# A change to a kernel

A Trainium2 kernel in raw Bass. Each change is traced through the code before it is run; then its result is given, and at the end why.

## The inputs

The reference program's inputs, by name, type and shape:

~~~text
L0_attn_x: float32 [4, 512, 512]
L0_attn_Wq: float32 [512, 512]
L0_attn_bq: float32 [512]
L0_attn_Wk: float32 [512, 512]
L0_attn_bk: float32 [512]
L0_attn_Wv: float32 [512, 512]
L0_attn_bv: float32 [512]
L0_attn_Wo: float32 [512, 512]
L0_attn_bo: float32 [512]
L0_ffn_gate_cp: float32 [8134]
L0_ffn_up_cp: float32 [8134]
L0_ffn_down_cp: float32 [8134]
~~~

## The kernel

This version passes the check below. Parts that the changes do not touch are left out, as marked.

~~~python
import math
from contextlib import ExitStack
import numpy as np
import concourse.bass as bass
from concourse import mybir
F32 = mybir.dt.float32
F32R = mybir.dt.float32r
F16 = mybir.dt.float16
BF16 = mybir.dt.bfloat16
U8 = mybir.dt.uint8
U32 = mybir.dt.uint32
ALU = mybir.AluOpType
ACT = mybir.ActivationFunctionType
AX_X = mybir.AxisListType.X
P = 128
B, S, D = 4, 512, 512
H, HD = 16, 32
# ... lines 18 to 20 left out
QT = S // P
# ... lines 22 to 25 left out
NG = INTER // P
ZR = P // 2
MOM = 20
# ... lines 29 to 32 left out
CHUNKS = 1 + NG // 4
ROLES = 3
ST_UNITS = 3
# ... lines 36 to 41 left out
RING = 8
EDGE = 3 * HD
ROWS = EDGE + 2
# ... lines 45 to 55 left out
def tile_rows():
    t, seg = grid()
    phase = (t - seg).reshape(INTER, D)[:, 0]
    order = np.argsort(-phase, kind="stable").reshape(NG, P)
# ... lines 60 to 63 left out
def blend_shifted(at, step):
    out = np.zeros((4, 4, len(at)))
    for m in range(4):
        for d in range(m + 1):
            out[:, d] += CATMULL[:, m, None] * math.comb(m, d) * at ** (m - d) * step**d
# ... lines 69 to 78 left out
def weight_plan():
# ... lines 80 to 82 left out
    index = np.zeros((CHUNKS, P, 4, 512), np.int64)
    tap = np.arange(-1, 3)[:, None]
    block = np.arange(D)[None, :] * INTER + np.arange(NG)[:, None] * P
    for e in range(2):
        for n in range(NG):
            s = seg[block[n]] + e
            poly = blend_shifted(t[block[n] + P // 2] - s, SCALE * delta)
            for d in range(4):
                row = e * ZR + 4 * n + d
                factor[0, row] = poly[:, d]
                index[0, row] = s[None] + tap
    t2, seg2, rows = t.reshape(INTER, D), seg.reshape(INTER, D), tile_rows()
    for g in range(NG):
        of, cols = 1 + g // 4, slice(g % 4 * P, (g % 4 + 1) * P)
        first = seg2[rows[g], 0]
        for p, (lo, hi) in enumerate(pieces(g)):
# ... lines 99 to 103 left out
            at = t2[rows[g], 0] + mid * delta - s
            poly = blend_shifted(at, SCALE * delta)
            for d in range(4):
                factor[of, 4 * p + d, :, cols] = poly[:, d]
                index[of, 4 * p + d, :, cols] = s[None] + tap
        for r, h in enumerate(windows(g)):
            if h < D:
                s = seg2[rows[g], h]
                factor[of, MOM + r, :, cols] = blend(t2[rows[g], h] - s)
                index[of, MOM + r, :, cols] = s[None] + tap
    factor[1:, ZR:] = factor[1:, :ZR]
    index[1:, ZR:] = index[1:, :ZR]
    return factor, np.clip(index, 0, N_CTRL - 1)
# ... lines 117 to 125 left out
BM_PAIRS = [(m, c) for m, chunks in enumerate(((0, 1, 2), (1, 2, 3), (3,))) for c in chunks]
BM_COLS = len(BM_PAIRS) * 2 * P
BD_COLS = NG * 2 * P
def shape_constants():
    t, seg = grid()
    rows = tile_rows()
    factor, _ = weight_plan()
# ... lines 133 to 145 left out
    key = np.arange(S)
    dist = np.broadcast_to((key - (S - 1)).astype(np.float32), (P, S)).copy()
    dist[(key[None, :] - (S - P)) > np.arange(P)[:, None]] = MASKED
    head = np.arange(P)[:, None] % HPC + HPC * np.arange(KC)
    scale = HD**-0.5 * 2.0 ** (8.0 / H * (head + 1))
    moments = bm.transpose(2, 0, 1, 3).reshape(P, BM_COLS)
    pieces_of = bd.reshape(NG, 2, P, P).transpose(2, 0, 1, 3).reshape(P, BD_COLS)
    zeros = np.zeros((P, 2 * B * (XT_ROWS - D) * S // P), np.float32)
    return {"c_basis": factor, "c_phase": np.concatenate([moments, pieces_of, zeros], axis=1),
            "c_mask": mask.reshape(P, -1).view(np.uint32), "c_dist": dist, "c_ident": np.eye(P, dtype=np.float32), "c_scale": scale.astype(np.float32)}
def control_windows(points):
    _, index = weight_plan()
    out = np.empty(index.shape, points[0].dtype)
    out[0] = points[2][index[0]]
    for e in range(2):
        rows = slice(e * ZR, (e + 1) * ZR)
        out[1:, rows] = points[e][index[1:, rows]]
# ... lines 163 to 165 left out
def later(b):
    return not isinstance(b, int) or b > 0
def rows_of(ap, index):
    if isinstance(index, int):
        return ap[index]
    return ap[bass.ds(index, 1)].rearrange("a p n -> (a p) n")
def build_kernel(nc, x, wq, wk, wv, wo, bq, bk, bv, bo, cpts, c_factor, c_bases, c_mask, c_dist, c_ident, c_scale,
                 out):
    bases_d = nc.dram_tensor("bases_scratch", (P, BM_COLS + BD_COLS), F32, kind="Internal").ap()
    moment_d = bases_d[:, 0:BM_COLS]
    piece_d = bases_d[:, BM_COLS:]
    c_zero = c_bases[:, BM_COLS + BD_COLS:]
    xt_d = nc.dram_tensor("xt_scratch", (B * 2, XT_ROWS, S), F32, kind="Internal").ap()
    mom_d = nc.dram_tensor("moment_scratch", (B * 2, NG, MOM, S), F32, kind="Internal").ap()
    mid_d = nc.dram_tensor("mid_scratch", (B * QT, P, D), F32, kind="Internal").ap()
    x_t = x.rearrange("b (t p) d -> (b t) p d", p=P)
    out_t = out.rearrange("b (t p) d -> (b t) p d", p=P)
    with ExitStack() as outer:
        def sems(ctx, *names):
            return [ctx.enter_context(nc.semaphore(n)) for n in names]
        psum = [outer.enter_context(nc.psum_tensor(f"bank{i}", [P, 512], F32)) for i in range(8)]
# ... lines 187 to 196 left out
        xt_room = outer.enter_context(nc.sbuf_tensor("xt_room", [P, 2, KC, S], F32R))
        v_room = outer.enter_context(nc.sbuf_tensor("v_room", [P, QT, D], F32))
        mask = v_room[:].rearrange("p a n -> p (a n)").bitcast(U8).rearrange("p (g n) -> p g n", g=NG)
        res_st = sems(outer, *[f"res_st{t}" for t in range(QT)])
        xt_st, pad_st, bases_st, mask_ld, bme_ld = sems(outer, "xt_st", "pad_st", "bases_st", "mask_ld", "bme_ld")
        chunk_ld = sems(outer, *[f"chunk_ld{c}" for c in range(CHUNKS)])
        stored = (res_st, xt_st)
        def load_early(act):
            act.dma_start(mask.bitcast(U32).rearrange("p g n -> p (g n)"), c_mask).then_inc(mask_ld, 16)
            for c in range(2):
                act.dma_start(factor[c][:], c_factor[c]).then_inc(chunk_ld[c], 16)
                act.dma_start(taps[c][:], cpts[c]).then_inc(chunk_ld[c], 16)
# ... lines 209 to 224 stand in the diff
         12: [("c", 1)]}
SPLITS = {13: [(0, 0)], 14: [(0, 1)], 1: [(0, 2)], 2: [(0, 3)], 5: [(1, 0)], 6: [(1, 1)], 7: [(1, 2), (1, 3)]}
def slope(h):
    return 2.0 ** (-8.0 / H * (h + 1))
def place(key, s):
    kind, n = key
    if s < HALF:
        return -1 if kind == "o" or key in (("c", 2), ("c", 3)) else 0
    return 1 if kind in "xv" or (kind in "qk" and n == 0) else 0
def steps_keys(steps, before=True):
    return [key for s in steps for key in UNITS.get(s, []) + TURNS.get(s, []) if before or place(key, s) == 0]
W_PIECES = 8
STACK = 16 * 4
# ... lines 238 to 247 stand in the diff
    if not later(b) and key in PJ_FIRST:
        return 0, PJ_FIRST.index(key)
    n = body.index(key)
    if key in CARRIED and isinstance(b, int) and b == B - 1:
        n = at_end.index(key)
# ... lines 253 to 261 stand in the diff
        return None
    if s - n >= 0:
        return b, s - n
    return (b - 1, s - n + H) if later(b) else None
def active(table, s, carry):
    return [key for key in table.get(s, []) if carry or place(key, s) == 0]
def attention(nc, sems, psum, w_room, v_room, xt_room, stored, load_early, lay_out, weights, bq, bk, bv,
              c_dist, c_ident, c_scale, x_t, xt_d, mid_d):
    with ExitStack() as ctx:
        sb = lambda n, s, dt: ctx.enter_context(nc.sbuf_tensor(n, s, dt))
        w_hi, w_lo = w_room[:, 0], w_room[:, 1]
        dist = sb("dist", [P, S], F32)
        ident = sb("ident", [P, P], F32)
# ... lines 275 to 283 left out
        qk_full = sb("qk_full", [P, S], F32)
        parts = sb("parts", [P, 2, 2, 2, S], F32R)
        q_stack = sb("q_stack", [ROWS, RING, S], F32R)
        k_stack = sb("k_stack", [ROWS, RING, S], F32R)
        spill = sb("spill", [P, S], F32)
# ... lines 289 to 293 left out
        varp = sb("varp", [P, QT], F32)
        rstd = sb("rstd", [P, QT], F32)
        minus_half = sb("minus_half", [P, QT], F32)
        row_max = sb("row_max", [P, 2, QT], F32)
        shift = sb("shift", [QT, 1], F32)
        max_rows = sb("max_rows", [QT, 2, P], F32R)
        inv_sum = sb("inv_sum", [P, 2, QT], F32)
        work = sb("work", [P, 2 * 2 * PROBS], F32)
        probs = work[:, 0:2 * PROBS].rearrange("p (s n) -> p s n", s=2)
        probs16 = work[:, 2 * PROBS:4 * PROBS].bitcast(F16).rearrange("p (s e n) -> p s e n", s=2, e=2)
        at = 3 * 2 * D
# ... lines 305 to 315 stand in the diff
        res_st, xt_st = stored
        (ident_ld, const_ld, dist_ld, wh_ready, wl_ready, wl_pool, small_set,
         pj_full, ln_stats, ln_mv, ln_var, rstd_ready, xn_ready, xh_ready,
         full_ready, ql_ready, v_rest, v_mid, vh_ready, v_done, s_full, t_done, max_full, max_read, st_full, p_ready,
         hi_ready, lo_ready, av_full, av_read, ctx_ready, ch_ready, edge_set, edge_ld, edges, shift_ld) = sems(
            ctx, "ident_ld", "const_ld", "dist_ld", "wh_ready", "wl_ready", "wl_pool", "small_set", "pj_full", "ln_stats", "ln_mv",
            "ln_var", "rstd_ready", "xn_ready", "xh_ready", "full_ready", "ql_ready", "v_rest", "v_mid",
            "vh_ready", "v_done", "s_full", "t_done", "max_full", "max_read", "st_full", "p_ready",
            "p_hi_ready", "p_lo_ready", "av_full", "av_read", "ctx_ready", "ch_ready", "edge_set", "edge_ld", "edges",
            "shift_ld")
        block = ctx.enter_context(nc.Block())
# ... lines 327 to 330 left out
        def _(pe):
            def turn_x(b, t):
                bank, used = pj_use(("x", t), b)
                if later(b) or used:
                    pe.wait_ge(pj_free[bank], used)
                pe.wait_ge(xn_ready, QT * b + t + 1)
                if not later(b) and t == 0:
                    pe.wait_ge(ident_ld, 16)
                for c in range(KC):
                    mm = pe.transpose(pj_bank[bank][:, c * P:(c + 1) * P], x_in[:, t, c * P:(c + 1) * P],
                                      ident[:])
# ... lines 342 to 352 left out
            def project_qk(b, name, c, some=(0, 1, 2, 3)):
                bank, used = pj_use((name, c), b)
                m = "qk".index(name)
                if some[0] == 0:
                    pe.wait_ge(pj_free[bank], used)
                    if c == 0 and m == 0:
                        x_bank, x_used = pj_use(("x", QT - 1), b)
                        pe.wait_ge(pj_free[x_bank], x_used + 1)
                if not later(b) and c == 0:
                    pe.wait_ge(wl_ready, 2 * m + 2)
                cols = slice(c * P, (c + 1) * P)
                product(pj_bank[bank], [(w_hi[:, m, k, cols], w_lo[:, m, k, cols], xt_hi[:, k, :],
                                         xt_lo[:, k, :]) for k in range(KC)], some)
            def project_v(b, t, some=(0, 1, 2, 3)):
                bank, used = pj_use(("v", t), b)
                if some[0] == 0:
                    pe.wait_ge(pj_free[bank], used)
                    x_bank, x_used = pj_use(("x", t), b)
                    pe.wait_ge(pj_free[x_bank], x_used + 1)
                if not later(b) and t == 0 and some[0] == 0:
                    pe.wait_ge(wl_pool, 2)
                rows = slice(t * P, (t + 1) * P)
                product(pj_bank[bank], [(xt_hi[:, k, rows], xt_lo[:, k, rows], w_hi[:, 2, k, :],
                                         w_lo[:, 2, k, :]) for k in range(KC)], some)
            def scores(b, s, i):
                c, h = divmod(s, HPC)
                if h % 2 == 0 and i == 0:
                    for m in range(2):
# ... lines 381 to 394 stand in the diff
                    if not later(b) and s == 0:
                        pe.wait_ge(edges, 2)
                        pe.wait_ge(small_set, 5)
                    pe.wait_ge(max_ld[s % 2], 8 * H * b + 16 * (s // 2 + 1))
                if later(b) or g >= 2:
                    pe.wait_ge(p_ready, ST_UNITS * H * b + g - 1)
                bank, slot = st_bank[g % 2], s % RING
                if u == 2:
                    pe.matmul(bank[:, P:3 * P], k_stack[:, slot, 3 * P:], q_stack[:, slot, 2 * P:], start=True,
                              stop=False)
                    pe.matmul(bank[:, 2 * P:3 * P], ahead[:], ident16[:], start=False, stop=True)
                n = S - u * P
                pe.matmul(bank[:, 0:n], k_stack[:, slot, u * P:(u + 1) * P], q_stack[:, slot, u * P:], start=True,
                          stop=False)
                pe.matmul(bank[:, 0:P], ahead[:], ident16[:], start=False, stop=True).then_inc(st_full, 1)
            def weigh_values(b, s, i):
                if i == 0:
                    if later(b) or s >= 1:
                        pe.wait_ge(av_read, H * b + s)
                    if not later(b) and s == 0:
# ... lines 415 to 419 left out
                for j in range(i + 1):
                    block = slice(OFF[j] + (i - j) * P, OFF[j] + (i - j + 1) * P)
                    pe.matmul(av_bank[:, i * VALUES:(i + 1) * VALUES], probs16[:, s % 2, 0, block],
                              v_parts[:, j, s, :], start=(j == 0), stop=False)
                    mm = pe.matmul(av_bank[:, i * VALUES:i * VALUES + 2 + 2 * HD], probs16[:, s % 2, 1, block],
# ... lines 425 to 427 left out
            def turn_ctx(b, c):
                bank, used = pj_use(("c", c), b)
                pe.wait_ge(pj_free[bank], used)
                pe.wait_ge(ctx_ready, H * b + HPC * (c + 1))
                for q in range(QT):
                    mm = pe.transpose(pj_bank[bank][:, q * P:(q + 1) * P], ctx_sb[:, c % 2, q, :], ident[:])
                mm.then_inc(pj_full, 1)
            def project_out(b, q, some=(0, 1, 2, 3)):
                bank, used = pj_use(("o", q), b)
                if q == 0:
                    c_bank, c_used = pj_use(("c", max(some) if len(some) < KC else KC - 1), b)
                if some[0] == 0:
                    pe.wait_ge(pj_free[bank], used)
                if q == 0:
                    pe.wait_ge(pj_free[c_bank], c_used + 1)
                if some[0] == 0:
                    if q == 0:
                        if not later(b):
                            pe.wait_ge(wl_pool, 4)
                rows = slice(q * P, (q + 1) * P)
                product(pj_bank[bank], [(ctx_t[:, 0, c, rows], ctx_t[:, 1, c, rows],
                                         w_hi[:, 3, c, :], w_lo[:, 3, c, :]) for c in range(KC)], some)
            def unit(b, s, key, some=(0, 1, 2, 3)):
                of, (kind, n) = b + place(key, s), key
                if kind in "qk":
                    project_qk(of, kind, n, some)
                elif kind == "v":
                    project_v(of, n, some)
                else:
                    project_out(of, n, some)
# ... lines 458 to 471 stand in the diff
                for key in early:
                    unit(b, s, key, (0, 1))
                if own:
                    scores(b, s, 2)
                if crossed:
                    scores_t(*crossed, 1)
                if own:
                    scores(b, s, 3)
                for key in early:
                    unit(b, s, key, (2,))
                if crossed:
                    scores_t(*crossed, 2)
# ... lines 484 to 493 stand in the diff
                    (turn_x if key[0] == "x" else turn_ctx)(b + place(key, s), key[1])
            for t in range(QT):
                turn_x(0, t)
            project_qk(0, "q", 0)
            project_qk(0, "k", 0)
            for t in range(3):
                project_v(0, t)
            for s in range(HALF):
                step(0, s, False)
                if s == 0:
                    project_v(0, 3)
            with pe.Fori(1, B) as b:
                for s in range(HALF, H):
                    step(b - 1, s, True)
                for s in range(HALF):
                    step(b, s, True)
            for s in range(HALF, H + AV_LAG):
# ... lines 511 to 522 stand in the diff
            def norm_stats(b, tiles):
                for t in tiles:
                    dve.wait_ge(x_ld[t], 16 * b + 16)
                    dve.bn_stats(stats[:, t, :], x_in[:, t, :]).then_inc(ln_stats, 1)
                dve.wait_ge(ln_stats, QT * b + tiles[-1] + 1)
                dve.nop(nofuse=True)
                for t in tiles:
                    dve.bn_aggr(meanvar[:, t, :], stats[:, t, :]).then_inc(ln_mv, 1)
                dve.wait_ge(ln_mv, QT * b + tiles[-1] + 1)
                two = slice(tiles[0], tiles[-1] + 1)
                dve.tensor_scalar(varp[:, two], meanvar[:, two, 1], EPS, None, ALU.add).then_inc(ln_var, 1)
# ... lines 534 to 538 left out
            def x_low(b, t):
                bank, _ = pj_use(("x", t), b)
                rows = slice(t * P, (t + 1) * P)
                dve.wait_ge(xh_ready, QT * b + t + 1)
                if later(b) and t == 0:
                    dve.wait_ge(xt_st, 32 * b)
                dve.tensor_tensor(xt_lo[:, :, rows], pj_bank[bank][:, :].rearrange("p (c n) -> p c n", c=KC),
                                  xt_hi[:, :, rows].bitcast(F32), ALU.subtract).then_inc(pj_free[bank], 1)
            def v_take(b, t):
                bank, _ = pj_use(("v", t), b)
                dve.wait_ge(pj_full, pj_total(("v", t), b))
                if later(b) and t == 0:
                    dve.wait_ge(v_done, 2 * QT * b)
                dve.tensor_tensor(v_full[:, t, :], pj_bank[bank][:, :], bv_all[:], ALU.add
                                  ).then_inc(pj_free[bank], 1)
# ... lines 554 to 564 left out
            def bias_and_max(b, s, tiles):
                if (later(b) or s >= 2) and tiles[0] == 0:
                    dve.wait_ge(max_full, H * b + s - 1)
                if not later(b) and s == 0 and tiles[0] == 0:
                    dve.wait_ge(edges, 2)
                if (later(b) or s >= 1) and tiles[0] == 0:
                    dve.wait_ge(t_done, 64 * b + 4 * s)
                for i in tiles:
                    n = (i + 1) * P
                    at = (0, S, P, S)[i]
                    if i == 3:
                        dve.wait_ge(t_done, 64 * b + 4 * s + 2)
# ... lines 577 to 583 stand in the diff
                dve.wait_ge(av_full, H * b + s + 1)
                if later(b) or s >= 2:
                    dve.wait_ge(ctx_ready, H * b + s - 1)
                heads = av_bank[:, 0:QT * VALUES].rearrange("p (q n) -> p q n", q=QT)
                dve.reciprocal(inv_sum[:, s % 2, :], heads[:, :, 0])
                dve.tensor_reduce(ctx_tmp[:, s % 2], heads[:, :, 2:].rearrange("p q (t d) -> p q d t", t=3),
                                  AX_X, ALU.add).then_inc(av_read, 1)
                dve.wait_ge(av_read, H * b + s + 1)
                if h == 0 and (later(b) or c >= 2):
                    dve.wait_ge(pj_full, pj_total(("c", (c - 2) % KC), b if c >= 2 else b - 1))
                dve.tensor_tensor(ctx_sb[:, c % 2, :, h * HD:(h + 1) * HD], ctx_tmp[:, s % 2],
                                  inv_sum[:, s % 2, :].unsqueeze(2).broadcast_to([P, QT, HD]),
                                  ALU.mult).then_inc(ctx_ready, 1)
            def ctx_low(b, c):
                bank, _ = pj_use(("c", c), b)
                dve.wait_ge(ch_ready, KC * b + c + 1)
                dve.tensor_tensor(ctx_t[:, 1, c, :], pj_bank[bank][:, :], ctx_t[:, 0, c, :].bitcast(F32),
                                  ALU.subtract).then_inc(pj_free[bank], 1)
            def add_residual(b, q):
                bank, _ = pj_use(("o", q), b)
                dve.wait_ge(pj_full, pj_total(("o", q), b))
                dve.wait_ge(res_ld[q], 16 * b + 16)
                dve.tensor_tensor(x_in[:, q, :], pj_bank[bank][:, :], x_in[:, q, :], ALU.add
                                  ).then_inc(pj_free[bank], 1)
            def step(b, s, carry, carried):
                weighed = back(b, s, AV_LAG)
                last = (s - 1) % H
                before = b - 1 if s == 0 else b
                if s > H or (s == 0 and not later(b)):
                    units = turns = []
                else:
                    units = [(before + place(key, last), key) for key in active(UNITS, last, carried)]
                    turns = [(before + place(key, last), key) for key in active(TURNS, last, carried)]
                if s < H:
                    bias_and_max(b, s, (0, 1))
# ... lines 619 to 625 stand in the diff
                if s < H:
                    bias_and_max(b, s, (2, 3))
                if not later(b) and s == 0:
                    v_split(b, 0, 0)
                    v_split(b, 0, 1)
                if s == 4:
                    for of, (_, c) in turns:
                        ctx_low(of, c)
                if s == H + 1:
                    ctx_low(b, 2)
                if weighed:
                    normalize(*weighed)
                if carry and s == 9:
                    norm_apply(b + 1, 0)
                    norm_apply(b + 1, 1)
                if carry and s == 10:
                    norm_apply(b + 1, 2)
# ... lines 643 to 650 stand in the diff
                    norm_stats(b + 1, (2 * s - 16, 2 * s - 15))
                for half, t in SPLITS.get(s, []):
                    if s >= HALF:
                        if carry:
                            v_split(b + 1, half, t)
                    else:
                        v_split(b, half, t)
            def w_low(n):
                dve.wait_ge(wh_ready, n + 1)
                dve.tensor_tensor(w_piece(w_lo, n), w_raw[:, n % 3], w_piece(w_hi, n).bitcast(F32),
                                  ALU.subtract).then_inc(wl_ready, 1)
# ... lines 662 to 667 left out
            x_low(0, 0)
            x_low(0, 1)
            w_low(1)
            x_low(0, 2)
            x_low(0, 3)
# ... lines 673 to 679 left out
            dve.wait_ge(pj_free[bank], used + 1)
# ... lines 681 to 683 left out
            dve.tensor_scalar(ahead[:], dist[:, S - P:], -1e30, MASKED, ALU.is_lt, ALU.mult).then_inc(small_set, 1)
            dve.tensor_copy(ident16[:], ident[:]).then_inc(small_set, 1)
# ... lines 686 to 698 left out
            ctx_low(B - 1, KC - 1)
            for q in range(QT):
                add_residual(B - 1, q)
        @block.scalar
        def _(act):
            def x_high(b, t):
                bank, _ = pj_use(("x", t), b)
                act.wait_ge(pj_full, pj_total(("x", t), b))
                if later(b) and t == 0:
                    act.wait_ge(xt_st, 32 * b)
                act.copy(xt_hi[:, :, t * P:(t + 1) * P],
                         pj_bank[bank][:, :].rearrange("p (c n) -> p c n", c=KC)).then_inc(xh_ready, 1)
            def qk_high(b, name, c):
                m = "qk".index(name)
                bank, _ = pj_use((name, c), b)
                scale = q_scale[:, c:c + 1] if m == 0 else 1.0
                bias = b_scaled[:, c:c + 1] if m == 0 else b_qk[:, 1, c:c + 1]
                act.wait_ge(pj_full, pj_total((name, c), b))
                if later(b) or c > 0 or m > 0:
                    act.wait_ge(ql_ready, 8 * b + 2 * c + m)
                act.activation(qk_full[:], pj_bank[bank][:, :], ACT.Identity, bias=bias,
                               scale=scale).then_inc(full_ready, 1)
                if later(b) or c >= 2:
                    for half in range(2):
                        act.wait_ge(stacked[m][c % 2][half], 2 * STACK * b + STACK * (c // 2))
                act.activation(parts[:, c % 2, m, 0, :], pj_bank[bank][:, :], ACT.Identity, bias=bias,
                               scale=scale).then_inc(pj_free[bank], 1)
            def v_high(b, half, t):
                heads = slice(half * HALF, (half + 1) * HALF)
                if half == 0:
                    bank, used = pj_use(("v", t), b)
                    act.wait_ge(pj_free[bank], used + 1)
                if (later(b) or half) and t == 0:
                    if later(b):
                        act.wait_ge(av_full, H * (b - 1) + HALF * (half + 1))
                act.copy(v_parts[:, t, heads, 2:2 + HD],
                         v_full[:, t, :].rearrange("p (h d) -> p h d", h=H)[:, heads]).then_inc(vh_ready, 1)
            def take_max(b, s):
                act.wait_ge(max_full, H * b + s + 1)
                if not later(b) and s == 0:
# ... lines 739 to 755 stand in the diff
                                   ACT.Exp, scale=slope(s)).then_inc(p_ready, 1)
            def ctx_high(b, c):
                bank, _ = pj_use(("c", c), b)
                act.wait_ge(pj_full, pj_total(("c", c), b))
# ... lines 760 to 771 stand in the diff
                for key in active(TURNS, s, carry):
                    (x_high if key[0] == "x" else ctx_high)(b + place(key, s), key[1])
                for half, t in SPLITS.get((s + 1) % H, []) if s < H else []:
                    if s >= HALF - 1 and carry and half == 0:
                        v_high(b + 1, half, t)
                    elif s < HALF - 1:
                        v_high(b, half, t)
            def w_high(n):
                act.wait_ge(w_ld[n % 3], 16 * (n // 3 + 1))
                act.copy(w_piece(w_hi, n), w_raw[:, n % 3]).then_inc(wh_ready, 1)
            act.dma_start(ident[:], c_ident).then_inc(ident_ld, 16)
# ... lines 783 to 786 left out
            x_high(0, 2)
            x_high(0, 3)
            for n in range(2, 6):
                w_high(n)
            act.wait_ge(const_ld, 16 * 4)
            act.wait_ge(small_set, 3)
            qk_high(0, "q", 0)
            w_high(6)
            qk_high(0, "k", 0)
            w_high(7)
            for t in range(2):
# ... lines 798 to 803 stand in the diff
                for s in range(HALF):
                    step(b, s, True)
            for s in range(HALF, H + AV_LAG):
                step(B - 1, s, False)
                if s == H - 4:
                    act.wait_ge(pj_full, pj_total(("k", KC - 1), B - 1))
                    act.wait_ge(v_done, 2 * QT * B)
                    load_early(act)
                if s == H:
                    ctx_high(B - 1, 2)
            ctx_high(B - 1, KC - 1)
            act.activation(warm[:], ident[0:1, 0:1], ACT.Silu)
        @block.gpsimd
        def _(pool):
# ... lines 818 to 822 left out
            def qk_low(b, name, c):
                m = "qk".index(name)
                bank, used = pj_use((name, c), b)
                pool.wait_ge(pj_free[bank], used + 1)
# ... lines 827 to 832 left out
            def step(b, s, carry, carried):
                halved = back(b, s, HALVE_LAG)
                if carry and s in (9, 10):
# ... lines 836 to 838 left out
                if s < H and (s or later(b)):
                    for key in active(UNITS, (s - 1) % H, carried):
                        if key[0] in "qk":
                            qk_low(b + place(key, s - 1), *key)
            pool.memset(spill[EDGE:ROWS, 0:S], -1.0).then_inc(edge_set, 1)
# ... lines 844 to 849 left out
            edge = spill[EDGE:ROWS, 0:S].unsqueeze(1).broadcast_to([2, RING, S])
            pool.tensor_copy(k_stack[EDGE:ROWS, :, :], edge).then_inc(edges, 1)
            pool.tensor_scalar(q_stack[EDGE:ROWS, :, :], edge, 0.0, 1.0, ALU.mult, ALU.add).then_inc(edges, 1)
# ... lines 853 to 872 left out
        def _(sp):
            def load_x(b, t):
                sp.dma_start(x_in[:, t, :], rows_of(x_t, QT * b + t)).then_inc(x_ld[t], 16)
            def store_xt(b):
                bank, used = pj_use(("x", QT - 1), b)
                sp.wait_ge(pj_free[bank], used + 1)
# ... lines 879 to 882 left out
            def stack(b, c, half):
# ... lines 884 to 886 left out
                for h in (2 * half, 2 * half + 1):
                    n = HPC * c + h
                    if later(b) or n >= RING:
                        sp.wait_ge(st_full, ST_UNITS * H * b + ST_UNITS * (n - RING + 1))
                        sp.nop(nofuse=True)
                    q, k = parts[h:P:HPC, c % 2, 0], parts[h:P:HPC, c % 2, 1]
                    for room, m, values in (
                            (q_stack[0:2 * HD], 0, q.rearrange("d e n -> d (e n)")), (q_stack[2 * HD:EDGE], 0, q[:, 0]),
                            (k_stack[0:2 * HD], 1, k[:, 0].unsqueeze(1).broadcast_to([HD, 2, S])),
                            (k_stack[2 * HD:EDGE], 1, k[:, 1])):
                        sp.dma_start(room[:, n % RING, :].bitcast(F32), values.bitcast(F32)
                                     ).then_inc(stacked[m][c % 2][half], 16)
            def load_max(b, s):
                sp.wait_ge(max_read, H * b + s + 1)
                sp.nop(nofuse=True)
                sp.dma_start(q_stack[EDGE:EDGE + 1, s % RING, :].bitcast(F32), max_rows[:, s % 2, :].bitcast(F32)
# ... lines 903 to 905 left out
            def store_sum(b, q):
                bank, used = pj_use(("o", q), b)
                sp.wait_ge(pj_free[bank], used + 1)
                sp.nop(nofuse=True)
                sp.dma_start(rows_of(mid_d, QT * b + q), x_in[:, q, :]).then_inc(res_st[q], 16)
            def load_piece(n):
# ... lines 912 to 914 left out
                elif n >= 3:
# ... lines 916 to 924 left out
                sp.dma_start(room, values).then_inc(const_ld, 16)
            load_piece(2)
            sp.dma_start(dist[:], c_dist).then_inc(dist_ld, 16)
            sp.wait_ge(edge_set, 1)
            sp.nop(nofuse=True)
            sp.dma_start(shift[:], c_dist[P - 1:P, P - 1:S:P], allow_slow_non_contiguous=True
                         ).then_inc(shift_ld, 16)
            sp.dma_start(spill[EDGE + 1:ROWS, 0:S], c_dist[P - 1:P, :]).then_inc(edge_ld, 16)
            for n in range(3, W_PIECES):
                load_piece(n)
# ... lines 935 to 941 stand in the diff
                    stack(0, (s + 2) // 4, s % 2)
                load_max(0, s)
            with sp.Fori(1, B) as b:
                for t in range(QT):
                    load_x(b, t)
                load_max(b - 1, 8)
                load_max(b - 1, 9)
                stack(b - 1, 3, 0)
                load_max(b - 1, 10)
                stack(b - 1, 3, 1)
# ... lines 952 to 957 left out
                load_max(b - 1, 12)
                load_max(b - 1, 13)
                stack(b, 0, 0)
                load_max(b - 1, 14)
                stack(b, 0, 1)
                load_max(b - 1, 15)
                load_max(b, 0)
                load_max(b, 1)
                stack(b, 1, 0)
                load_max(b, 2)
# ... lines 968 to 979 stand in the diff
                for q in range(QT):
                    sp.wait_ge(res_st[q], 16 * b)
                sp.nop(nofuse=True)
            for q in range(QT):
                load_residual(B - 1, q)
            load_max(B - 1, 8)
            load_max(B - 1, 9)
            stack(B - 1, 3, 0)
            load_max(B - 1, 10)
            stack(B - 1, 3, 1)
            for s in range(11, H):
                load_max(B - 1, s)
            for q in range(QT):
                store_sum(B - 1, q)
# ... lines 994 to 1020 left out
def used_before(at):
    pair = ORDER[at][3]
    return next((item for item in ORDER[at - 1::-1] if item[3] == pair), None) if at else None
def pair_of(kind, n, half=0):
    return next(p for what, m, h, p in ORDER if (what, m, h) == (kind, n, half))
def ffn(nc, sems, psum, w_room, v_room, xt_room, w_at, stored, mask, factor, taps, bm_early, early, cpts, c_factor,
        moment_d, piece_d, xt_d, mom_d, mid_d, bo, out_t):
    pad_st, mask_ld, bme_ld, chunk_ld = early
    KB = 1024
    with ExitStack() as ctx:
        sb = lambda n, s, dt: ctx.enter_context(nc.sbuf_tensor(n, s, dt))
        def alias(name, shape, dt, at):
            return nc.alloc_sbuf_tensor_at(name, shape, dt, offset=at)
# ... lines 1034 to 1036 left out
        z = sb("z", [P, NG, S], F32R)
        bm = sb("bm", [P, len(BM_PAIRS), 2, P], F32R)
        mom_st = sb("mom_st", [P, 2, 2, S], F32R)
# ... lines 1040 to 1044 left out
        in_hi = sb("in_hi", [P, 2, S], F32R)
        in_lo = sb("in_lo", [P, 2, S], F32R)
        silu = sb("silu", [P, 2, S], F32)
        inner = sb("inner", [P, 2, S], F32)
# ... lines 1049 to 1056 left out
        pairs = (psum[0:2], psum[2:4])
        sum_bank = psum[4:8]
        res_st, xt_st = stored
        made = sems(ctx, *[f"made{c}" for c in range(CHUNKS)])
        made_hi = sems(ctx, *[f"made_hi{c}" for c in range(CHUNKS)])
        made_lo = sems(ctx, *[f"made_lo{c}" for c in range(CHUNKS)])
        dup_ld = sems(ctx, *[f"dup_ld{c}" for c in range(CHUNKS)])
        bd_ld = sems(ctx, "bd_ld0", "bd_ld1")
        mom_sv = sems(ctx, "mom_sv0", "mom_sv1")
        z_ld = sems(ctx, *[f"z_ld{g}" for g in range(NG)])
        zm_ld = sems(ctx, *[f"zm_ld{q}" for q in range(4)])
        mid_ld = sems(ctx, *[f"mid_ld{q}" for q in range(QT)])
        out_st = sems(ctx, *[f"out_st{q}" for q in range(QT)])
        (bm_ld, xt_ld, bo_ld, bo_added, mom_full, mom_hi, mom_lo, gen_full, start_read, w_merged, wh_ready, wl_ready,
         gate_full, up_full, silu_ready, inner_ready, ih_ready, il_ready, down_done, tile_full, sum_ready) = sems(
            ctx, "bm_ld", "xt_ld", "bo_ld", "bo_added", "mom_full", "mom_hi", "mom_lo", "gen_full", "start_read",
            "w_merged", "wh_ready", "wl_ready", "gate_full", "up_full", "silu_ready", "inner_ready", "ih_ready",
            "il_ready", "down_done", "tile_full", "sum_ready")
        block = ctx.enter_context(nc.Block())
# ... lines 1076 to 1102 left out
        def _(pe):
            def room_for(at):
                before = used_before(at)
                if before is None:
                    return
                kind, n, half, _ = before
                if kind == "gu":
                    pe.wait_ge(inner_ready, n + 1)
                elif kind == "gen":
# ... lines 1112 to 1114 left out
            def moments(t, half, pair):
                if t == 0 and half == 0:
                    pe.wait_ge(bme_ld, 16)
                elif half == 0:
# ... lines 1119 to 1122 left out
                for i, m in enumerate(MOM_TILES[half]):
                    some = [(n, c) for n, (of, c) in enumerate(BM_PAIRS) if of == m]
# ... lines 1125 to 1167 left out
            for at, (kind, n, half, p) in enumerate(ORDER):
                if kind == "down":
                    down(n)
                    continue
                room_for(at)
                if kind == "mom":
                    moments(n, half, pairs[p])
                elif kind == "gen":
# ... lines 1176 to 1179 left out
        def _(act):
# ... lines 1181 to 1226 left out
            for kind, n, half, _ in ORDER[4:]:
                if kind == "gu":
# ... lines 1229 to 1232 left out
                elif kind == "gen":
                    down_start(n)
                    down_high(n)
                elif kind == "mom":
                    moment_high(n, half)
        @block.vector
        def _(dve):
# ... lines 1240 to 1283 left out
            for kind, n, half, _ in ORDER[4:]:
                if kind == "gu":
# ... lines 1286 to 1293 left out
                elif kind == "gen":
                    merge(n)
                    down_low(n)
                elif kind == "mom":
# ... lines 1298 to 1300 left out
        def _(pool):
# ... lines 1302 to 1325 left out
        def _(sp):
# ... lines 1327 to 1348 left out
            def load_windows(t, g):
# ... lines 1350 to 1353 left out
                for e in range(2):
                    rows = bass.AP(xt_d.tensor, ((2 * b + e) * XT_ROWS + 8 * g) * S,
                                   [[S, WIN], [WIN_STEP * S, 4], [1, S]])
                    at = e * ZR + MOM
                    sp.dma_start(z[at:at + 4 * WIN, g, :].bitcast(F32), rows
# ... lines 1359 to 1399 left out
            sp.wait_ge(pad_st, 16)
# ... lines 1401 to 1454 left out
def kernel(**inputs):
# ... lines 1456 to 1467 left out
    args = [nc.dram_tensor(n, arrays[n].shape, mybir.dt.from_np(arrays[n].dtype), kind="ExternalInput").ap()
            for n in order]
    result = nc.dram_tensor("result", (B, S, D), F32, kind="ExternalOutput").ap()
# ... lines 1471 to 1473 left out
~~~

## The check

Each version is built for the chip and then run in the instruction-level simulator with its race detector on. The run must end, and the outputs must be finite and agree with the reference within bounds. A version can fail by a data race, a semaphore race, a deadlock, NaN or inf, wrong values, a read of memory that it has not written, or a refusal by the build. The simulator fills memory that was never written with NaN and refuses most reads of bytes that still belong to an earlier tile.

## Change 1, to the kernel above

~~~diff
--- before.py
+++ after.py
@@ -209,16 +209,16 @@
             act.wait_ge(bases_st, 16)
             act.dma_start(bm_early[:].bitcast(F32).rearrange("p k e n -> p (k e n)"), moment_d).then_inc(bme_ld, 16)
             act.dma_start(factor[2][:], c_factor[2]).then_inc(chunk_ld[2], 16)
-        def lay_out(sp):
-            sp.dma_start(bases_d, c_bases[:, 0:BM_COLS + BD_COLS]).then_inc(bases_st, 16)
+        def lay_out(act):
+            act.dma_start(bases_d, c_bases[:, 0:BM_COLS + BD_COLS]).then_inc(bases_st, 16)
             pad = xt_d[:, D:XT_ROWS, :].rearrange("a r n -> a (r n)").rearrange("a (k n) -> a k n", k=P // (2 * B))
-            sp.dma_start(pad, c_zero.rearrange("(a k) n -> a k n", a=2 * B)).then_inc(pad_st, 16)
+            act.dma_start(pad, c_zero.rearrange("(a k) n -> a k n", a=2 * B)).then_inc(pad_st, 16)
         attention(nc, sems, psum, w_room, v_room, xt_room, stored, load_early, lay_out,
                   (wq, wk, wv, wo), bq, bk, bv, c_dist, c_ident, c_scale, x_t, xt_d, mid_d)
         ffn(nc, sems, psum, w_room, v_room, xt_room, w_at, stored, mask, factor, taps, bm_early,
             (pad_st, mask_ld, bme_ld, chunk_ld), cpts, c_factor, moment_d, piece_d, xt_d, mom_d, mid_d, bo, out_t)
 HALF = H // 2
-UNITS = {0: [("q", 1)], 1: [("k", 1)], 2: [("q", 2)], 3: [("o", 0)], 4: [("o", 1)], 5: [("k", 2)], 6: [("o", 2)],
+UNITS = {0: [("q", 1)], 1: [("k", 1)], 2: [("q", 2)], 3: [("k", 2)], 4: [("o", 0)], 5: [("o", 1)], 6: [("o", 2)],
          7: [("o", 3)], 8: [("q", 3)], 9: [("k", 3)], 11: [("v", 0), ("v", 1)], 12: [("q", 0)],
          13: [("k", 0)], 14: [("v", 2)], 15: [("v", 3)]}
 TURNS = {0: [("c", 2)], 3: [("c", 3)], 8: [("c", 0)], 9: [("x", 0), ("x", 1)], 10: [("x", 2), ("x", 3)],
@@ -238,10 +238,8 @@
 PJ_FIRST = [("x", t) for t in range(QT)] + [("q", 0), ("k", 0), ("v", 0), ("v", 1), ("v", 2), ("q", 1), ("v", 3),
                                             ("k", 1)] + steps_keys(range(2, HALF), before=False)
 PJ_BODY = steps_keys([*range(HALF, H), *range(HALF)])
-PJ_BODY_ENDS = list(PJ_BODY)
-PJ_BODY_ENDS.remove(("o", 0))
-PJ_BODY_ENDS.insert(PJ_BODY_ENDS.index(("c", 3)) + 1, ("o", 0))
-PJ_LAST = [("q", 3), ("c", 0), ("k", 3), ("c", 1), ("c", 2), ("o", 0), ("o", 1), ("c", 3), ("o", 2), ("o", 3)]
+PJ_BANKS = 2
+PJ_LAST = [("q", 3), ("c", 0), ("k", 3), ("c", 1), ("c", 2), ("o", 0), ("c", 3), ("o", 1), ("o", 2), ("o", 3)]
 PJ_LAST_ENDS = [("q", 3), ("c", 0), ("k", 3), ("c", 1), ("c", 2), ("c", 3)] + [("o", t) for t in range(QT)]
 CARRIED = [("q", 3), ("k", 3)] + [("c", c) for c in range(KC)] + [("o", t) for t in range(QT)]
 def pj_before(key, b, body=PJ_BODY, at_end=PJ_LAST):
@@ -253,9 +251,9 @@
     return (b if key in CARRIED else b - 1), len(PJ_FIRST) + n
 def pj_use(key, b):
     times, rest = pj_before(key, b)
-    return rest % 3, times * (len(PJ_BODY) // 3) + rest // 3
+    return rest % PJ_BANKS, times * (len(PJ_BODY) // PJ_BANKS) + rest // PJ_BANKS
 def pj_total(key, b):
-    times, rest = pj_before(key, b, PJ_BODY_ENDS, PJ_LAST_ENDS)
+    times, rest = pj_before(key, b, PJ_BODY, PJ_LAST_ENDS)
     return times * len(PJ_BODY) + rest + 1
 def back(b, s, n):
     if s - n >= H:
@@ -305,11 +303,10 @@
         w_raw = work[:, 0:at].rearrange("p (s c n) -> p s c n", s=3, c=2)
         ctx_sb = sb("ctx_sb", [P, 2, QT, P], F32)
         ctx_t = sb("ctx_t", [P, 2, KC, S], F32R)
-        pj_bank, score_bank, av_bank = [psum[0], psum[1], psum[6]], psum[2:4], psum[7]
-        st_bank = psum[4:6]
+        pj_bank, score_bank, st_bank, max_bank, av_bank = psum[0:2], psum[2:4], psum[4:6], psum[6], psum[7]
         x_ld = sems(ctx, *[f"x_ld{t}" for t in range(QT)])
         w_ld = sems(ctx, "w_ld0", "w_ld1", "w_ld2")
-        pj_free = sems(ctx, "pj_free0", "pj_free1", "pj_free2")
+        pj_free = sems(ctx, "pj_free0", "pj_free1")
         stacked = [[sems(ctx, f"{m}_stacked{c}a", f"{m}_stacked{c}b") for c in range(2)] for m in "qk"]
         max_ld = sems(ctx, "max_ld0", "max_ld1")
         res_ld = sems(ctx, *[f"res_ld{t}" for t in range(QT)])
@@ -381,14 +378,14 @@
                         pe.wait_ge(stacked[m][c % 2][h // 2], 2 * STACK * b + STACK * (c // 2 + 1))
                 if later(b) or 4 * s + i >= 2:
                     pe.wait_ge(t_done, 64 * b + 4 * s + i - 1)
-                if i == 1 and (later(b) or s >= 1):
-                    pe.wait_ge(max_read, H * b + s)
                 n = max(2, i + 1) * P
-                pe.matmul(score_bank[(s + i) % 2][:, 0:n], q_stack[0:EDGE, s % RING, i * P:(i + 1) * P],
+                pe.matmul(score_bank[i % 2][:, 0:n], q_stack[0:EDGE, s % RING, i * P:(i + 1) * P],
                           k_stack[0:EDGE, s % RING, 0:n], start=True, stop=True).then_inc(s_full, 1)
             def turn_max(b, s):
                 pe.wait_ge(t_done, 64 * b + 4 * s + 4)
-                pe.transpose(score_bank[s % 2][0:QT, 0:P], row_max[:, s % 2, :], ident[:]).then_inc(max_full, 1)
+                if later(b) or s >= 1:
+                    pe.wait_ge(max_read, H * b + s)
+                pe.transpose(max_bank[0:QT, 0:P], row_max[:, s % 2, :], ident[:]).then_inc(max_full, 1)
             def scores_t(b, s, u):
                 g = ST_UNITS * s + u
                 if u == 0:
@@ -458,14 +455,14 @@
             def step(b, s, carry):
                 own, before, crossed, weighed = (back(b, s, n) for n in (0, 1, ST_LAG, AV_LAG))
                 units, turns = active(UNITS, s, carry), active(TURNS, s, carry)
-                early, rest = ([], units) if s == 4 else (units[:1], units[1:])
-                if before:
-                    turn_max(*before)
+                early, rest = units[:1], units[1:]
                 for i in range(2):
                     if own:
                         scores(b, s, i)
                 if crossed:
                     scores_t(*crossed, 0)
+                if before:
+                    turn_max(*before)
                 for i in range(2):
                     if weighed:
                         weigh_values(*weighed, i)
@@ -484,10 +481,8 @@
                 for i in range(2, QT):
                     if weighed:
                         weigh_values(*weighed, i)
-                for key in early if s != 3 else []:
+                for key in early:
                     unit(b, s, key, (3,))
-                if s == 4 and carry:
-                    project_out(b - 1, 0, (3,))
                 for key in rest:
                     unit(b, s, key)
                 for key in turns:
@@ -511,12 +506,11 @@
                 step(B - 1, s, False)
                 if s == H:
                     turn_ctx(B - 1, 2)
-                elif H < s < H + 3:
-                    project_out(B - 1, s - H - 1, (0, 1, 2))
+                elif s == H + 1:
+                    project_out(B - 1, 0, (0, 1, 2))
             turn_ctx(B - 1, KC - 1)
-            for q in range(2):
-                project_out(B - 1, q, (3,))
-            for q in range(2, QT):
+            project_out(B - 1, 0, (3,))
+            for q in range(1, QT):
                 project_out(B - 1, q)
         @block.vector
         def _(dve):
@@ -577,7 +571,7 @@
                     dve.wait_ge(s_full, 64 * b + 4 * s + i + 1)
                     dve.nop(nofuse=True)
                     dve.tensor_tensor_reduce(
-                        spill[:].bitcast(BF16)[:, at:at + n], score_bank[(s + i) % 2][:, 0:n], dist[:, S - n:S],
+                        spill[:].bitcast(BF16)[:, at:at + n], score_bank[i % 2][:, 0:n], dist[:, S - n:S],
                         1.0, -3.4e38, ALU.add, ALU.max, row_max[:, s % 2, i:i + 1]).then_inc(t_done, 1)
             def normalize(b, s):
                 c, h = divmod(s, HPC)
@@ -619,7 +613,7 @@
                 for of, (kind, n) in units:
                     if kind == "v":
                         v_take(of, n)
-                    elif kind == "o" and n > 0:
+                    elif kind == "o":
                         add_residual(of, n)
                 if not later(b) and s in (0, 1):
                     v_take(b, s + 2)
@@ -643,8 +637,6 @@
                     norm_apply(b + 1, 3)
                 for of, (kind, n) in turns if s != 4 else []:
                     (x_low if kind == "x" else ctx_low)(of, n)
-                if carry and s == 4:
-                    add_residual(b - 1, 0)
                 if carry and s == HALF - 1:
                     add_residual(b - 1, QT - 1)
                 if carry and s in (8, 9):
@@ -739,17 +731,17 @@
                     act.wait_ge(shift_ld, 16)
                 if later(b) or s >= 2:
                     act.wait_ge(max_ld[s % 2], 8 * H * b + 16 * (s // 2))
-                act.activation(max_rows[:, s % 2, :], score_bank[s % 2][0:QT, 0:P], ACT.Identity, bias=shift[:, 0:1],
+                act.activation(max_rows[:, s % 2, :], max_bank[0:QT, 0:P], ACT.Identity, bias=shift[:, 0:1],
                                scale=1.0).then_inc(max_read, 1)
             def probs_high(b, s):
                 act.wait_ge(p_ready, ST_UNITS * H * b + ST_UNITS * (s + 1))
                 if later(b) or s >= 2:
                     act.wait_ge(av_full, H * b + s - 1)
                 act.copy(probs16[:, s % 2, 0, :], probs[:, s % 2, :]).then_inc(hi_ready, 1)
-            def exponentials(b, s):
-                if later(b) or s >= 2:
+            def exponentials(b, s, units):
+                if units[0] == 0 and (later(b) or s >= 2):
                     act.wait_ge(lo_ready, H * b + s - 1)
-                for u in range(ST_UNITS):
+                for u in units:
                     g = ST_UNITS * s + u
                     act.wait_ge(st_full, ST_UNITS * H * b + g + 1)
                     act.activation(probs[:, s % 2, ST_AT[u]:ST_AT[u] + ST_COLS[u]], st_bank[g % 2][:, 0:ST_COLS[u]],
@@ -760,12 +752,14 @@
                 act.copy(ctx_t[:, 0, c, :], pj_bank[bank][:, :]).then_inc(ch_ready, 1)
             def step(b, s, carry):
                 before, crossed, halved = (back(b, s, n) for n in (1, ST_LAG, HALVE_LAG))
-                if before:
-                    take_max(*before)
                 if halved:
                     probs_high(*halved)
                 if crossed:
-                    exponentials(*crossed)
+                    exponentials(*crossed, (0,))
+                if before:
+                    take_max(*before)
+                if crossed:
+                    exponentials(*crossed, (1, 2))
                 for key in active(UNITS, s, carry):
                     if key[0] in "qk":
                         qk_high(b + place(key, s), *key)
@@ -798,6 +792,8 @@
                 v_high(0, 0, t)
             for s in range(HALF):
                 step(0, s, False)
+                if s == 4:
+                    lay_out(act)
             with act.Fori(1, B) as b:
                 for s in range(HALF, H):
                     step(b - 1, s, True)
@@ -935,7 +931,6 @@
             stack(0, 0, 0)
             stack(0, 0, 1)
             store_xt(0)
-            lay_out(sp)
             load_max(0, 0)
             for s in range(1, HALF):
                 if s in (2, 3, 6, 7):
@@ -968,12 +963,12 @@
                 stack(b, 1, 1)
                 load_max(b, 3)
                 load_max(b, 4)
-                store_sum(b - 1, 0)
                 load_max(b, 5)
                 stack(b, 2, 0)
-                store_sum(b - 1, 1)
+                store_sum(b - 1, 0)
                 load_max(b, 6)
                 stack(b, 2, 1)
+                store_sum(b - 1, 1)
                 store_sum(b - 1, 2)
                 store_sum(b - 1, 3)
                 load_max(b, 7)
~~~

### Trace

**Step 1. Hunks in order.**
- `lay_out` takes `act`: two DRAM-to-DRAM copies, on `bases_st` and `pad_st`.
- `UNITS`: ("k",2) moves from step 5 to 3, ("o",0) from 3 to 4, ("o",1) from 4 to 5.
- `PJ_BODY_ENDS` is removed, `PJ_BANKS = 2` is added and `PJ_LAST` is reordered.
- `pj_use` takes modulo 2 instead of 3; `pj_total` uses `PJ_BODY`.
- `pj_bank` becomes `psum[0:2]`, `max_bank` becomes `psum[6]`, and `pj_free` has two semaphores.
- PE `scores` drops its `max_read` wait and uses `score_bank[i % 2]`. `turn_max` writes `max_bank` behind `max_read`.
- PE `step`: `turn_max` moves after the first `scores_t`, and the special cases at steps 3 and 4 go.
- PE tail: `project_out` pieces are reordered.
- DVE: `score_bank[i % 2]`; `add_residual` for o0 joins the normal unit loop.
- ACT: `take_max` reads `max_bank` and sits between exponentials 0 and (1, 2). `lay_out(act)` follows s == 4.
- SP: `lay_out` goes, and `store_sum` 0 and 1 come later.

**Step 2. Projection order.** `PJ_FIRST` is x0..x3, q0, k0, v0, v1, v2, q1, v3, k1, then q2 and k2 from steps 2 and 3: 14 entries. `PJ_BODY` by index is q3 0, c0 1, k3 2, x0 3, x1 4, x2 5, x3 6, v0 7, v1 8, q0 9, c1 10, k0 11, v2 12, v3 13, q1 14, c2 15, k1 16, q2 17, k2 18, c3 19, o0 20, o1 21, o2 22, o3 23. That is 24 entries, divisible by 2, so banks alternate consistently across iterations: each use waits for the release of the use two places earlier.

**Step 3. Does `pj_total` match completion order?** With o0 wholly in step 4, k2 and c3 finish in step 3 before it, as `PJ_BODY` says. In the tail c2 and c3 finish before o0 (its last part follows `turn_ctx(B - 1, KC - 1)`), matching `PJ_LAST_ENDS`. The counts agree.

**Step 4. The max bank.** `turn_max` waits `max_read >= H*b + s`, so the previous `take_max` has finished reading bank 6. `take_max` waits `max_full`. Its new input is in PSUM, which ScalarE may read. For score banks, score i waits `t_done >= 64b + 4s + i - 1`. For i = 0 of head s that covers score 2 of head s-1, the last user of bank 0; for i = 1 it covers score 3. The reuse is closed by those waits.

**Step 5. k2 two steps earlier.** Act `qk_high` waits `ql_ready >= 8b + 5`, reached after q2's low part, since the q/k order is unchanged. The `parts` slot is protected by the `stacked` waits for 128b + 64, met by `stack(b, 0, ...)`, issued before. No cycle appears there.

**Step 6. Prologue with two banks.** x2 waits for x0's release and x3 for x1's; DVE issues `x_low(0, 0)` and `x_low(0, 1)` before the later two. Some startup lines are left out. q1 (use 9) waits for v1. v3 (use 10) comes after step 0 and waits for v2, which DVE takes in step 0. q2 (use 12) waits for v3, taken in DVE step 1 ahead of its second pair of scores. k2 (use 13) waits for k1. Nothing printed blocks here.

**Step 7. Loop iteration b = 1, steps 8 to 10.** q3 (use 14) waits for q2, and c0 (15) for k2. In step 9, k3 (16) waits for q3, and x0 (17) waits for c0, released at the end of DVE step 9. x0 stands at the end of PE step 9, after all four scores, so DVE can get there. x1 (18) waits for k3. At the end of PE step 10, x2 (19) waits for x0 and x3 (20) for x1. Both are released by `x_low` at the end of DVE step 10, whose scores were already issued. These pass.

**Step 8. Step 11: can v0 start?** `early` is [("v", 0)]. PE runs `scores(0, 11, 0)`, `scores(0, 11, 1)`, `scores_t(..., 0)`, `turn_max` and two `weigh_values`. It then runs `for key in early: unit(b, s, key, (0, 1))`, before `scores(b, s, 2)`. `place(("v", 0), 11)` is 1, so this is `project_v(1, 0, (0, 1))`. Its rest is 14 + 7 = 21: bank 1, used = 10. It executes `pe.wait_ge(pj_free[bank], used)`, that is `pj_free1 >= 10`. Earlier uses of bank 1 are 1, 3, ..., 19: exactly ten, and use 19 is x2 of batch 1. Each use increments once, so x2's release is indispensable.

**Step 9. Who releases x2?** Only `x_low(1, 2)`, through `.then_inc(pj_free[bank], 1)`. DVE `step` takes turns from `last = (s - 1) % H`, so x2, turned in step 10, belongs to DVE step 11. Lines 619 to 625 hold only `v_take` and `add_residual`. The `for of, (kind, n) in turns if s != 4` loop stands after `bias_and_max(b, s, (2, 3))`. No other printed DVE statement calls `x_low` in between.

**Step 10. What does that second `bias_and_max` need?** For b = 0, s = 11, i = 2 it executes `dve.wait_ge(s_full, 64 * b + 4 * s + i + 1)`, i.e. 47. PE has issued 44 + 2 = 46 scores. The 47th is `scores(0, 11, 2)`, placed after v0's blocked wait on the same PE stream. PE waits for DVE's `x_low`, and DVE waits for PE's score 2: a cycle. Act cannot break it, as `x_high` does not increment `pj_free`.

**Step 11. Did the third bank matter?** With three banks the body index 7 waited for index 4, x1, released at the end of DVE step 10. That explains why the same instruction order worked before; the modulus change alone closes the cycle.

**Step 12. Remaining places.** Step 12's q0 waits for v0, which DVE takes between its two score pairs, so no second cycle of this kind. Step 14's v2 waits for c1, released in DVE step 13; o2 waits for o0, released in DVE step 5; o3 waits for o1, released in DVE step 6. `lay_out` on Act precedes `load_early`, whose `bases_st` wait orders the moment load. The delayed `store_sum` calls wait on `pj_free` and move in program order only.

**Step 13. Weighing.** The cycle in steps 8 to 10 is independent of timing and occurs in the first loop iteration. No earlier race was found in the printed lines. The forecast is a hang, with PE at `pj_free1 >= 10` and DVE at `s_full >= 47`.

Verdict before the run: it deadlocks (chance of passing: 4 in 100).

### Result

The version deadlocked.

~~~text
DeadlockException: Deadlock detected!
simulate(): machine quiescent with 7 timeline(s) still parked — deadlock:
  Core 0: PE waits for DVE, DVE waits for PE.
  The program has branches, so an instruction said to be still to come may never run.
  Core 0: PE is stuck at I-797 (EventSemaphore, just before kernel.py:345): pj_free1 (Sem122) is 9 and must be >= 10. DVE I-2812 (TensorTensor, kernel.py:594) adds 1 on each pass of its loop, and DVE is stuck in that loop at I-2887; 16 more instructions would add to it.
  Core 0: DVE is stuck at I-2887 (EventSemaphore, just before kernel.py:573): s_full (Sem157) is 46 and must be >= 47. PE I-493 (Matmult, kernel.py:382) adds 1 on each pass of its loop, and PE is stuck in that loop at I-797; 95 more instructions would add to it.
  Core 0: SP is stuck at I-4930 (EventSemaphore, just before kernel.py:898): max_read (Sem160) is 11 and must be >= 12. ACT I-3802 (Activation, kernel.py:734) adds 1 on each pass of its loop, and ACT is stuck in that loop at I-3924; 24 more instructions would add to it.
  Core 0: ACT is stuck at I-3924 (Activation, kernel.py:747): st_full (Sem161) is 28 and must be >= 29. PE I-507 (Matmult, kernel.py:406) adds 1 on each pass of its loop, and PE is stuck in that loop at I-797; 77 more instructions would add to it.
  Core 0: PL is stuck at I-4548 (TensorTensor, kernel.py:827): p_hi_ready (Sem163) is 9 and must be >= 10. ACT I-3786 (TensorCopy, kernel.py:740) adds 1 on each pass of its loop, and ACT is stuck in that loop at I-3924; 26 more instructions would add to it.
~~~

## Trying a fix

Steps 8 to 10 of the trace found this cycle. PE holds at `pj_free1` 9, needing 10, inside `project_v`; DVE holds at `s_full` 46, needing 47. A repair must let PE issue scores 2 and 3 of step 11 before v0 waits for x2.

~~~diff
--- before.py
+++ after.py
@@ -456,5 +456,5 @@
                 own, before, crossed, weighed = (back(b, s, n) for n in (0, 1, ST_LAG, AV_LAG))
                 units, turns = active(UNITS, s, carry), active(TURNS, s, carry)
-                early, rest = units[:1], units[1:]
+                early, rest = ([], units) if s == 11 else (units[:1], units[1:])
                 for i in range(2):
                     if own:
~~~

At step 11 v0 now follows all four scores and `weigh_values`, so DVE can finish both score pairs and `normalize` and reach `x_low` for x2 and x3, which free v0 and v1. Completion order stays v0, v1, so `pj_total` holds. Every other early unit waits for a release that DVE or ACT makes without a later PE score. The remaining risk is a race or a hang in later iterations or the tail, which the first run never reached. Chance of passing: 88 in 100.

The patched version passed the check.

The pass confirms that with v0 behind the scores of step 11 all batches and the tail end cleanly; the patched version was not run on a chip. The patch cures the fault and gives up only the interleaving of v0 with the PE work of step 11: scores 2 and 3, the later `scores_t` calls and the last `weigh_values` calls. "A repair must let PE issue scores 2 and 3" is too strong: the printed code would also allow `x_low` before `bias_and_max(b, s, (2, 3))`, since it waits for ACT's step 10.

## Why change 1 failed

Each engine stops at an unmet wait in its own stream, as the code and the message show. In the passing kernel, v0 waited for the use three places earlier, x1, released at the end of DVE step 10, before the scores of step 11.

A chip would hang too, since the Trainium skill's architecture page gives every engine its own instruction stream, synchronised only by semaphores (not run).

The trace in hindsight. The forecast was right, and for the real cause. Steps 8 to 10 decided it, and they hold. Step 11 rightly names x1 as what the third bank made v0 wait for. Step 6 rested partly on left-out startup lines; the run reached step 11 of the first loop iteration (`step(b - 1, s, True)` with `b` = 1, so the scores are batch 0's), and startup did not block. The patched version's pass bears out, for the simulator only, steps 3 and 4 about counts and the max bank. It leaves the DVE order as the change had it and moves only v0 on PE, so it also bears out step 12's finding that the later places hold no second cycle.

To carry over. When a rotation loses a bank, recompute for each unit which earlier use it now waits for, and check that the releasing instruction does not stand behind a wait on work that the blocked engine issues after the blocked wait in its own stream.
